# A change to a kernel

A Trainium2 kernel in Tile for eight cores. Each change is traced through the code before it is run; then its result is given, and at the end why.

## The inputs

From the reference program:

~~~python
kernel_name = 'mk_prb_d1_jaxref_r4_85c1eb'
~~~

The reference program's inputs, by name, type and shape, before any split over the cores:

~~~text
L0_attn_x: bfloat16 [4, 512, 512]
L0_attn_w_in: bfloat16 [512, 2320]
L0_attn_conv_w: bfloat16 [1280, 4]
L0_attn_conv_b: bfloat16 [1280]
L0_attn_dt_bias: bfloat16 [16]
L0_attn_A_log: bfloat16 [16]
L0_attn_D: bfloat16 [16]
L0_attn_norm_w: bfloat16 [1024]
L0_attn_w_out: bfloat16 [1024, 512]
L0_ffn_W1: bfloat16 [2048, 512]
L0_ffn_W2: bfloat16 [512, 2048]
L0_ffn_W3: bfloat16 [2048, 512]
~~~

## The kernel

This version passes the check below.

~~~python
import numpy as np
import ml_dtypes
import concourse.bass as bass
from concourse import mybir
ACT = mybir.ActivationFunctionType
ALU = mybir.AluOpType
BF = mybir.dt.bfloat16
F32 = mybir.dt.float32
GROUPS = [list(range(8))]
ALL = ("core_a", "core_b", "hbm")
def input_shard_spec():
    return {
        "L0_attn_x": (("core_a", "core_b"), None, None),
        "L0_ffn_W1": (ALL, None),
        "L0_ffn_W2": (ALL, None),
        "L0_ffn_W3": (ALL, None),
    }
def _hadamard(n):
    h = np.array([[1.0]], dtype=np.float32)
    while h.shape[0] < n:
        h = np.block([[h, h], [h, -h]])
    return h.astype(np.float32)
def kernel(tc, ins, outs):
    nc = tc.nc
    pid = nc.partition_id()
    half = pid & 1
    even = pid & 6
    x_d = ins["L0_attn_x"]
    w_in = ins["L0_attn_w_in"]
    conv_w = ins["L0_attn_conv_w"]
    conv_b = ins["L0_attn_conv_b"]
    dt_bias = ins["L0_attn_dt_bias"]
    A_log = ins["L0_attn_A_log"]
    D_d = ins["L0_attn_D"]
    norm_w = ins["L0_attn_norm_w"]
    w_out = ins["L0_attn_w_out"]
    W1 = ins["L0_ffn_W1"]
    W2 = ins["L0_ffn_W2"]
    W3 = ins["L0_ffn_W3"]
    out = outs[0]
    ti = np.arange(128)
    had = _hadamard(128)
    common = np.concatenate([np.eye(128), ti[:, None] <= ti[None, :], ti[:, None] > ti[None, :], had, -had],
                            axis=1).astype(np.float32)
    tab = np.zeros((8, 128, 642), np.float32)
    tab[:, :, 0:640] = common
    tab[1::2, :, 640:] = 1.0
    tab_d = nc.inline_tensor(tab.reshape(8 * 128, 642).astype(ml_dtypes.bfloat16), "fftab")
    from contextlib import ExitStack
    st = ExitStack()
    with st:
        P1 = st.enter_context(tc.sbuf_pool(name="p1", bufs=1))
        W = st.enter_context(tc.sbuf_pool(name="wk", bufs=3))
        PM = st.enter_context(tc.psum_pool(name="pm", bufs=6))
        PT = st.enter_context(tc.psum_pool(name="pt", bufs=2))
        def sb(shape, dt, name, tag=None):
            return P1.tile(shape, dt, name=name, tag=tag or name)
        def mm_tile():
            return PM.tile([128, 512], F32, name="mm", tag="mm")
        def tr_tile():
            return PT.tile([128, 8, 128], BF, name="tr", tag="tr")
        nc.scalar.preload_act_table_set("natural_log_exp_and_others")
        ENG = mybir.EngineType
        xt = sb([128, 2, 512], BF, "xt")
        nc.sync.dma_start(out=xt[:], in_=x_d[0, bass.ds(half * 256, 256), :].rearrange("(c p) d -> p c d", p=128))
        ctab = sb([128, 642], BF, "ctab")
        nc.sync.dma_start(out=ctab[:], in_=tab_d[bass.ds(pid * 128, 128), :])
        sm = sb([10, 896], BF, "sm")
        nc.scalar.dma_start(out=sm[:, 0:512], in_=conv_w[:, :].rearrange("(b p) k -> b (p k)", p=128))
        nc.scalar.dma_start(out=sm[:, 512:640], in_=conv_b[:].rearrange("(b p) -> b p", p=128))
        xh = sb([4, 512], BF, "xh")
        nc.scalar.dma_start(out=xh[:], in_=x_d[0, bass.ds(half * 252, 4), :])
        dtb = sb([1, 16], BF, "dtb")
        nc.gpsimd.dma_start(out=dtb[:], in_=dt_bias[:].unsqueeze(0))
        alog = sb([128, 16], BF, "alog")
        nc.gpsimd.dma_start(out=alog[:], in_=A_log[:].partition_broadcast(128))
        wi = sb([128, 4, 2320], BF, "wi")
        wv = w_in[:, :].rearrange("(k p) e -> p k e", p=128)
        nc.sync.dma_start(out=wi[:, :, 2048:2320], in_=wv[:, :, 2048:2320])
        w1n = sb([128, 2, 512], BF, "w1n")
        nc.sync.dma_start(out=w1n[:], in_=W1[:, :].rearrange("(b p) d -> p b d", p=128))
        w3n = sb([128, 2, 512], BF, "w3n")
        nc.sync.dma_start(out=w3n[:], in_=W3[:, :].rearrange("(b p) d -> p b d", p=128))
        nc.sync.dma_start(out=wi[:, :, 1024:2048], in_=wv[:, :, 1024:2048])
        w2n = sb([64, 2048], BF, "w2n")
        nc.sync.dma_start(out=w2n[:], in_=W2[:, :])
        nc.sync.dma_start(out=wi[:, :, 0:1024], in_=wv[:, :, 0:1024])
        wo = sb([128, 8, 512], BF, "wo")
        nc.sync.dma_start(out=wo[:], in_=w_out[:, :].rearrange("(b p) d -> p b d", p=128))
        idb = ctab[:, 0:128]
        Tb = ctab[:, 128:256]
        Ub = ctab[:, 256:384]
        Hb = ctab[:, 384:512]
        Hn = ctab[:, 512:640]
        hf = ctab[:, 640:641]
        Ob = sb([1, 128], BF, "Ob")
        nc.gpsimd.memset(Ob[:], 1.0)
        eps = sb([128, 4], F32, "eps")
        nc.gpsimd.memset(eps[:], 1e-5)
        mv = sb([128, 3, 2], F32, "mv")
        nc.gpsimd.memset(mv[:], 1.0)
        Of = sb([128, 128], F32, "Of")
        nc.gpsimd.memset(Of[:], 1.0)
        mhalf = sb([128, 4], F32, "mhalf")
        nc.gpsimd.memset(mhalf[:], -0.5)
        nc.gpsimd.memset(sm[:, 640:896], 0.0)
        nc.gpsimd.dma_start(out=sm[0:8, 640:768], in_=norm_w[:].rearrange("(b p) -> b p", p=128))
        dsm = sb([8, 2], BF, "dsm")
        nc.gpsimd.dma_start(out=dsm[:], in_=D_d[:].rearrange("(b q) -> b q", q=2))
        TUf = sb([128, 256], F32, "TUf")
        nc.gpsimd.tensor_copy(TUf[:], ctab[:, 128:384])
        def hv(ap):
            return ap.rearrange("p (h e) -> p h e", e=64)
        st.enter_context(tc.manual_schedule(engines={ENG.PE, ENG.Activation, ENG.DVE}))
        st6 = sb([128, 3, 6], F32, "st6")
        lnv = sb([128, 3], F32, "lnv")
        rstd = sb([128, 3], F32, "rstd")
        xn = sb([128, 2, 512], BF, "xn")
        xnh = sb([4, 512], BF, "xnh")
        def rstd_of(c, n):
            nc.scalar.activation(lnv[0:n, c:c + 1], mv[0:n, c, 1:2], ACT.Ln, bias=eps[0:n, 0:1])
            nc.scalar.activation(rstd[0:n, c:c + 1], lnv[0:n, c:c + 1], ACT.Exp, scale=-0.5)
        for c in range(2):
            nc.vector.bn_stats(st6[:, c, :], xt[:, c, :])
            nc.vector.bn_aggr(mv[:, c, :], st6[:, c, :])
            rstd_of(c, 128)
        trs = tr_tile()
        tv = trs[:].rearrange("p a b -> p (a b)")
        cwv = sm[:, 0:512].rearrange("b (p k) -> b k p", k=4)
        for k in range(4):
            nc.tensor.transpose(tv[:, k * 10:(k + 1) * 10], cwv[:, k, :], idb[0:10, 0:10])
        nc.tensor.transpose(tv[:, 40:50], sm[:, 512:640], idb[0:10, 0:10])
        cwp = sb([128, 10, 4, 2], BF, "cwp")
        cbc = sb([128, 10], F32, "cbc")
        xnT = sb([128, 4, 260], BF, "xnT")
        trx = []
        for c in range(2):
            nc.vector.tensor_scalar(xn[:, c, :], xt[:, c, :], mv[:, c, 0:1], rstd[:, c:c + 1],
                                    ALU.subtract, ALU.mult)
            if c == 0:
                nc.vector.tensor_copy(cwp[:], tv[:, 0:40].rearrange("p (k b) -> p b k", k=4).unsqueeze(3)
                                      .to_broadcast([128, 10, 4, 2]))
                nc.vector.tensor_copy(cbc[:], tv[:, 40:50])
            tr = tr_tile()
            for k in range(4):
                nc.tensor.transpose(tr[:, k, :], xn[:, c, k * 128:(k + 1) * 128], idb)
            trx.append(tr)
        nc.vector.tensor_copy(xnT[:, :, 4:132], trx[0][:, 0:4, :])
        nc.scalar.copy(xnT[:, :, 132:260], trx[1][:, 0:4, :])
        nc.vector.bn_stats(st6[0:4, 2, :], xh[:])
        nc.vector.bn_aggr(mv[0:4, 2, :], st6[0:4, 2, :])
        A128 = sb([128, 16], F32, "A128")
        nc.scalar.activation(A128[:], alog[:], ACT.Exp)
        psm = mm_tile()
        for c in range(2):
            o = psm[:, c * 16:(c + 1) * 16]
            for k in range(4):
                nc.tensor.matmul(o, lhsT=xnT[:, k, 4 + c * 128:132 + c * 128], rhs=wi[:, k, 2304:2320],
                                 start=(k == 0), stop=False)
            nc.tensor.matmul(o, lhsT=Ob[0:1, :], rhs=dtb[0:1, :], start=False, stop=True)
        dtr = sb([128, 32], F32, "dtr")
        nc.vector.tensor_copy(dtr[:], psm[:, 0:32])
        dab = sb([128, 32], F32, "dab")
        nc.scalar.activation(dab[:], dtr[:], ACT.Abs)
        nc.scalar.activation(dab[:], dab[:], ACT.Exp, scale=-1.0)
        nc.scalar.activation(dab[:], dab[:], ACT.Ln, bias=1.0)
        rstd_of(2, 4)
        rh = sb([4, 1], F32, "rh")
        mine = sb([128, 3, 1024], BF, "mine")
        wa = [sb([128, 8, 1024], BF, "wa%d" % i) for i in range(3)]
        w1a, w3a, w2a = wa
        w2v = w2a[:].rearrange("p r (j d) -> p r j d", d=64)
        xp = sb([128, 10, 260], BF, "xp")
        diag = sb([128, 10, 4, 128], BF, "diag")
        def wprep(i):
            src = (w1n, w3n)[i]
            tr = tr_tile()
            for k in range(4):
                for b in range(2):
                    nc.tensor.transpose(tr[:, 2 * k + b, :], src[:, b, k * 128:(k + 1) * 128], idb)
            return tr[:].rearrange("p a b -> p (a b)")
        def proj(b):
            pm = mm_tile()
            for k in range(4):
                nc.tensor.matmul(pm[:, 0:260], lhsT=wi[:, k, 1024 + b * 128:1152 + b * 128], rhs=xnT[:, k, :],
                                 start=(k == 0), stop=(k == 3))
            nc.vector.tensor_copy(xp[:, b, :], pm[:, 0:260])
        def mkdiag(b0, n):
            m = 4 * n
            nc.vector.tensor_tensor(
                diag[:, b0:b0 + n, :, :].rearrange("p b k (e t) -> p (b k) e t", t=2),
                idb.rearrange("p (e t) -> p e t", t=2).unsqueeze(1).to_broadcast([128, m, 64, 2]),
                cwp[:, b0:b0 + n, :, :].rearrange("p b k t -> p (b k) t").unsqueeze(2).to_broadcast([128, m, 64, 2]),
                ALU.mult)
        t1 = wprep(0)
        nc.scalar.copy(mine[:, 0, :], t1)
        dt = sb([128, 2, 16], F32, "dt")
        dtf = dt[:].rearrange("p c h -> p (c h)")
        nc.vector.scalar_tensor_tensor(dtf, dtr[:], 0.0, dab[:], ALU.max, ALU.add)
        dtA = sb([128, 2, 16], F32, "dtA")
        nc.vector.scalar_tensor_tensor(dtA[:], dt[:], -1.0,
                                       A128[:].unsqueeze(1).to_broadcast([128, 2, 16]), ALU.mult, ALU.mult)
        dtAf = dtA[:].rearrange("p c h -> p (c h)")
        dtAp = sb([128, 32, 2], BF, "dtAp")
        nc.vector.tensor_copy(dtAp[:], dtAf.unsqueeze(2).to_broadcast([128, 32, 2]))
        nc.vector.tensor_tensor(rh[:], rstd[0:4, 2:3], hf[0:4, :], ALU.mult)
        nc.vector.tensor_scalar(xnh[:], xh[:], mv[0:4, 2, 0:1], rh[:], ALU.subtract, ALU.mult)
        tr = tr_tile()
        for k in range(4):
            nc.tensor.transpose(tr[:, k, 0:4], xnh[:, k * 128:(k + 1) * 128], idb[0:4, 0:4])
        nc.vector.tensor_copy(xnT[:, :, 0:4], tr[:, 0:4, 0:4])
        R = sb([128, 2, 16, 128], BF, "R")
        Lm = sb([128, 2, 16, 128], BF, "Lm")
        def mkR(c, h0, n):
            nc.vector.tensor_tensor(
                R[:, c, h0:h0 + n, :].rearrange("p h (e t) -> p h e t", t=2),
                Tb.rearrange("p (e t) -> p e t", t=2).unsqueeze(1).to_broadcast([128, n, 64, 2]),
                dtAp[:, c * 16 + h0:c * 16 + h0 + n, :].unsqueeze(2).to_broadcast([128, n, 64, 2]), ALU.mult)
        def expL(c, g):
            pm = mm_tile()
            nc.tensor.matmul(pm[:], lhsT=Ub, rhs=R[:, c, 4 * g:4 * g + 4, :].rearrange("p h l -> p (h l)"),
                             start=True, stop=True)
            nc.scalar.activation(Lm[:, c, 4 * g:4 * g + 4, :].rearrange("p h l -> p (h l)"), pm[:], ACT.Exp)
        dec = sb([128, 96], F32, "dec")
        cdec = dec[:, 32:64].rearrange("p (c h) -> p c h", c=2)
        El = dec[:, 64:96].rearrange("p (c h) -> p c h", c=2)
        mkR(0, 0, 8)
        nc.tensor.matmul(psm[:, 32:64], lhsT=TUf[:, 128:256], rhs=dtAf, start=True, stop=True)
        nc.tensor.matmul(psm[:, 64:96], lhsT=Of[:], rhs=dtAf, start=True, stop=True)
        nc.tensor.matmul(psm[:, 96:128], lhsT=TUf[:, 0:128], rhs=dtAf, start=True, stop=True)
        nc.scalar.activation(dec[:], psm[:, 32:128], ACT.Exp)
        mkR(0, 8, 8)
        proj(8)
        expL(0, 0)
        expL(0, 1)
        proj(9)
        mkR(1, 0, 8)
        expL(0, 2)
        expL(0, 3)
        mkR(1, 8, 8)
        proj(0)
        expL(1, 0)
        expL(1, 1)
        mkdiag(8, 2)
        proj(1)
        expL(1, 2)
        expL(1, 3)
        mkdiag(0, 2)
        t3 = wprep(1)
        nc.scalar.copy(mine[:, 1, :], t3)
        proj(2)
        dtp = sb([128, 32, 2], BF, "dtp")
        nc.vector.tensor_copy(dtp[:], dtf.unsqueeze(2).to_broadcast([128, 32, 2]))
        ddp = sb([128, 32, 2], BF, "ddp")
        nc.vector.tensor_tensor(ddp[:], dec[:, 0:32].unsqueeze(2).to_broadcast([128, 32, 2]),
                                dtf.unsqueeze(2).to_broadcast([128, 32, 2]), ALU.mult)
        proj(3)
        mkdiag(2, 3)
        proj(4)
        proj(5)
        mkdiag(5, 3)
        xc = sb([128, 10, 256], BF, "xc")
        def conv(b):
            pm = mm_tile()
            for k in range(4):
                nc.tensor.matmul(pm[:, 0:256], lhsT=diag[:, b, k, :], rhs=xp[:, b, 1 + k:257 + k],
                                 start=(k == 0), stop=(k == 3))
            nc.scalar.activation(xc[:, b, :], pm[:, 0:256], ACT.Silu, bias=cbc[:, b:b + 1])
        zs = sb([128, 2, 1024], BF, "zs")
        def zproj(c, j):
            pm = mm_tile()
            for k in range(4):
                nc.tensor.matmul(pm[:], lhsT=xnT[:, k, 4 + c * 128:132 + c * 128],
                                 rhs=wi[:, k, j * 512:(j + 1) * 512], start=(k == 0), stop=(k == 3))
            nc.scalar.activation(zs[:, c, j * 512:(j + 1) * 512], pm[:], ACT.Silu)
        Xt = sb([128, 2, 1024], BF, "Xt")
        Xd = sb([128, 2, 1024], BF, "Xd")
        Xdd = sb([128, 2, 1024], BF, "Xdd")
        stf = sb([128, 1024], F32, "stf")
        tmp = sb([128, 1024], F32, "tmp")
        sout = sb([128, 1024], BF, "sout")
        def xtok(j):
            tr = tr_tile()
            for c in range(2):
                for b in range(4):
                    nc.tensor.transpose(tr[:, 4 * c + b, :], xc[:, 4 * j + b, c * 128:(c + 1) * 128], idb)
            nc.scalar.copy(Xt[:, :, j * 512:(j + 1) * 512], tr[:].rearrange("p (c b) e -> p c (b e)", c=2))
        def scale_tok(dst, j, f):
            for c in range(2):
                js = slice(j * 512, (j + 1) * 512)
                nc.vector.tensor_tensor(
                    dst[:, c, js].rearrange("p (h e t) -> p h e t", h=8, t=2),
                    Xt[:, c, js].rearrange("p (h e t) -> p h e t", h=8, t=2),
                    f[:, c * 16 + 8 * j:c * 16 + 8 * j + 8, :].unsqueeze(2).to_broadcast([128, 8, 32, 2]), ALU.mult)
        def state(j):
            js = slice(j * 512, (j + 1) * 512)
            pa = mm_tile()
            nc.tensor.matmul(pa[:], lhsT=Btok[:, 0, :], rhs=Xdd[:, 0, js], start=True, stop=True)
            pb = mm_tile()
            nc.tensor.matmul(pb[:], lhsT=Btok[:, 1, :], rhs=Xdd[:, 1, js], start=True, stop=True)
            nc.scalar.copy(stf[:, js], pa[:])
            nc.vector.tensor_tensor(hv(tmp[:, js]), hv(pa[:]),
                                    cdec[:, 1, 8 * j:8 * j + 8].unsqueeze(2).to_broadcast([128, 8, 64]), ALU.mult)
            nc.vector.tensor_tensor(sout[:, js], tmp[:, js], pb[:], ALU.add)
        nc.vector.tensor_copy(sm[0:8, 768:896].rearrange("b (q e) -> b q e", q=2),
                              dsm[:].unsqueeze(2).to_broadcast([8, 2, 64]))
        tr = tr_tile()
        tv = tr[:].rearrange("p a b -> p (a b)")
        for k in range(2):
            nc.tensor.transpose(tv[:, k * 10:10 + k * 10], sm[:, 640 + k * 128:768 + k * 128], idb[0:10, 0:10])
        nwD = sb([128, 20], F32, "nwD")
        nc.vector.tensor_copy(nwD[:], tv[:, 0:20])
        dgD = sb([128, 8, 128], BF, "dgD")
        for b in range(8):
            nc.gpsimd.tensor_scalar(dgD[:, b, :], idb, nwD[:, 10 + b:11 + b], None, ALU.mult)
        for b in range(8):
            nc.gpsimd.tensor_scalar(wo[:, b, :], wo[:, b, :], nwD[:, b:b + 1], None, ALU.mult)
        rr = sb([128, 2, 512], BF, "rr")
        nc.gpsimd.tensor_tensor(rr[:], xt[:], xn[:], ALU.add)
        conv(8)
        proj(6)
        conv(9)
        proj(7)
        conv(0)
        pg = mm_tile()
        for c in range(2):
            nc.tensor.matmul(pg[:, c * 128:(c + 1) * 128], lhsT=xc[:, 8, c * 128:(c + 1) * 128],
                             rhs=xc[:, 9, c * 128:(c + 1) * 128], start=True, stop=True)
        Gm = sb([128, 2, 128], BF, "Gm")
        nc.vector.tensor_tensor(Gm[:], pg[:, 0:256].rearrange("p (c l) -> p c l", c=2),
                                Tb.unsqueeze(1).to_broadcast([128, 2, 128]), ALU.mult)
        conv(1)
        conv(2)
        conv(3)
        Btok = sb([128, 2, 128], BF, "Btok")
        tr = tr_tile()
        for c in range(2):
            nc.tensor.transpose(tr[:, c, :], xc[:, 8, c * 128:(c + 1) * 128], idb)
        nc.vector.tensor_copy(Btok[:], tr[:, 0:2, :])
        conv(4)
        xtok(0)
        conv(5)
        scale_tok(Xdd, 0, ddp)
        conv(6)
        conv(7)
        state(0)
        zproj(0, 0)
        xtok(1)
        scale_tok(Xdd, 1, ddp)
        zproj(0, 1)
        tr = tr_tile()
        trv = tr[:].rearrange("p a b -> p (a b)")
        for j in range(16):
            nc.tensor.transpose(trv[:, j * 64:(j + 1) * 64], w2n[:, j * 128:(j + 1) * 128], idb[0:64, 0:64])
        w2t = sb([128, 1024], BF, "w2t")
        nc.scalar.copy(w2t[:], trv)
        zproj(1, 0)
        state(1)
        sh = sb([128, 8, 1024], BF, "sh")
        with tc.collective(replica_groups=GROUPS, shared_outs=[sh[:]], sems=1, stream="s") as cc:
            inc = cc.remote_dma_broadcast_einops(sh[:], sout[:], remote_sem=cc.sems[0], repeat="R p f -> S p R f")
            cc.wait_inc(cc.sems[0], inc, acquire=[sh[:]])
        zproj(1, 1)
        ta = sb([128, 1024], BF, "ta")
        tb = sb([128, 1024], BF, "tb")
        for g in range(2):
            pm = mm_tile()
            nc.tensor.matmul(pm[:], lhsT=Hb, rhs=w2t[:, 0:512], start=True, stop=False)
            nc.tensor.matmul(pm[:], lhsT=(Hb, Hn)[g], rhs=w2t[:, 512:1024], start=False, stop=True)
            nc.scalar.activation(ta[:, g * 512:(g + 1) * 512], pm[:], ACT.Copy, scale=float(1.0 / np.sqrt(2048.0)))
        scale_tok(Xd, 0, dtp)
        scale_tok(Xd, 1, dtp)
        for src, dst, s in ((ta[:], tb[:], 256), (tb[:], ta[:], 128), (ta[:], mine[:, 2, :], 64)):
            n = 1024 // (2 * s)
            sv = src.rearrange("p (n t s) -> p n t s", n=n, t=2)
            dv = dst.rearrange("p (n t s) -> p n t s", n=n, t=2)
            nc.vector.tensor_tensor(dv[:, :, 0, :], sv[:, :, 0, :], sv[:, :, 1, :], ALU.add)
            nc.vector.tensor_tensor(dv[:, :, 1, :], sv[:, :, 0, :], sv[:, :, 1, :], ALU.subtract)
        with tc.collective(replica_groups=GROUPS, shared_outs=[w[:] for w in wa], sems=3, stream="w") as cc:
            incs = [cc.remote_dma_broadcast_einops(wa[i][:], mine[:, i, :], remote_sem=cc.sems[i],
                                                   repeat="R p f -> S p R f") for i in range(3)]
            for i in range(3):
                cc.wait_inc(cc.sems[i], incs[i], acquire=[wa[i][:]])
        hT = sb([128, 16, 256], BF, "hT", "R")
        def ffn_up(r):
            pg1 = mm_tile()
            pu = mm_tile()
            for pp, w in ((pg1, w1a), (pu, w3a)):
                for i in range(2):
                    for k in range(4):
                        nc.tensor.matmul(pp[:, i * 256:(i + 1) * 256],
                                         lhsT=w[:, r, k * 256 + i * 128:k * 256 + i * 128 + 128],
                                         rhs=xnT[:, k, 4:260], start=(k == 0), stop=(k == 3))
            sg = W.tile([128, 512], BF, name="sg", tag="sg")
            nc.scalar.activation(sg[:], pg1[:], ACT.Silu)
            nc.vector.tensor_tensor(hT[:, 2 * r:2 * r + 2, :].rearrange("p a b -> p (a b)"), pu[:], sg[:], ALU.mult)
        for c in range(2):
            ffn_up(c)
            nc.vector.tensor_tensor(Lm[:, c, :, :], Lm[:, c, :, :],
                                    Gm[:, c, :].unsqueeze(1).to_broadcast([128, 16, 128]), ALU.mult)
        ffn_up(2)
        S0 = sb([128, 1024], BF, "S0")
        S1 = sb([128, 1024], BF, "S1")
        nc.vector.tensor_scalar(S0[:], sh[:, bass.ds(even, 1), :].rearrange("p a f -> p (a f)"), hf[:], None, ALU.mult)
        nc.vector.tensor_tensor(hv(tmp[:]), hv(S0[:]), cdec[:, 0, :].unsqueeze(2).to_broadcast([128, 16, 64]), ALU.mult)
        nc.vector.tensor_tensor(S1[:], tmp[:], stf[:], ALU.add)
        y = sb([128, 2, 1024], BF, "y", "w2n")
        t = sb([128, 2, 1024], BF, "t", "Xt")
        ssq = sb([128, 2], F32, "ssq")
        rs2 = sb([128, 2], F32, "rs2")
        junk = sb([128, 1024], BF, "junk", "ta")
        yT = sb([128, 8, 256], BF, "yT", "Xdd")
        def yoff(c, j):
            js = slice(j * 512, (j + 1) * 512)
            pm = mm_tile()
            nc.tensor.matmul(pm[:], lhsT=xc[:, 9, c * 128:(c + 1) * 128], rhs=(S0, S1)[c][:, js],
                             start=True, stop=True)
            nc.vector.tensor_tensor(hv(t[:, c, js]), hv(pm[:]),
                                    El[:, c, 8 * j:8 * j + 8].unsqueeze(2).to_broadcast([128, 8, 64]), ALU.mult)
        def yloc(c, j):
            pm = mm_tile()
            for b in range(4):
                nc.tensor.matmul(pm[:, b * 128:(b + 1) * 128], lhsT=xc[:, 4 * j + b, c * 128:(c + 1) * 128],
                                 rhs=dgD[:, 4 * j + b, :], start=(b == 0), stop=False)
            for h in range(8):
                hh = 8 * j + h
                nc.tensor.matmul(pm[:, h * 64:(h + 1) * 64], lhsT=Lm[:, c, hh, :],
                                 rhs=Xd[:, c, hh * 64:(hh + 1) * 64], start=False, stop=False)
            return pm
        def yadd(c, j, pm):
            js = slice(j * 512, (j + 1) * 512)
            nc.tensor.matmul(pm[:], lhsT=idb, rhs=t[:, c, js], start=False, stop=True)
            nc.vector.tensor_tensor(y[:, c, js], pm[:], zs[:, c, js], ALU.mult)
        def ynorm(c):
            nc.scalar.activation(junk[:], y[:, c, :], ACT.Square, accum_out=ssq[:, c:c + 1])
            nc.vector.scalar_tensor_tensor(ssq[:, c:c + 1], ssq[:, c:c + 1], 1.0 / 1024.0, eps[:, 0:1],
                                           ALU.mult, ALU.add)
            nc.gpsimd.tensor_tensor(rs2[:, c:c + 1], ssq[:, c:c + 1], mhalf[:, 0:1], ALU.pow)
        def ytr(c):
            nc.vector.tensor_scalar(y[:, c, :], y[:, c, :], rs2[:, c:c + 1], None, ALU.mult)
            tr = tr_tile()
            for b in range(8):
                nc.tensor.transpose(tr[:, b, :], y[:, c, b * 128:(b + 1) * 128], idb)
            nc.scalar.copy(yT[:, :, c * 128:(c + 1) * 128], tr[:])
        yoff(0, 0)
        yoff(0, 1)
        ya = yloc(0, 0)
        yb = yloc(0, 1)
        ffn_up(3)
        yadd(0, 0, ya)
        yadd(0, 1, yb)
        ynorm(0)
        yoff(1, 0)
        yoff(1, 1)
        ya = yloc(1, 0)
        yb = yloc(1, 1)
        ffn_up(4)
        yadd(1, 0, ya)
        yadd(1, 1, yb)
        ynorm(1)
        ffn_up(5)
        ytr(0)
        ffn_up(6)
        ytr(1)
        ffn_up(7)
        oo = sb([128, 2, 512], BF, "oo")
        ev = sb([128, 2, 8, 512], BF, "ev", "sh")
        for c in range(2):
            cs = slice(c * 128, (c + 1) * 128)
            pm = mm_tile()
            for b in range(8):
                nc.tensor.matmul(pm[:], lhsT=yT[:, b, cs], rhs=wo[:, b, :], start=(b == 0), stop=False)
            for b in range(16):
                nc.tensor.matmul(pm[:], lhsT=hT[:, b, cs], rhs=w2v[:, :, b, :], start=False, stop=(b == 15))
            nc.vector.tensor_tensor(oo[:, c, :], pm[:], rr[:, c, :], ALU.add)
        with tc.collective(replica_groups=GROUPS, shared_outs=[ev[:]], sems=2, stream="o") as cc:
            incs = [cc.remote_dma_broadcast_einops(ev[:, c, :, :], oo[:, c, :], remote_sem=cc.sems[c],
                                                   repeat="R p f -> S p R f") for c in range(2)]
            for c in range(2):
                cc.wait_inc(cc.sems[c], incs[c], acquire=[ev[:, c, :, :]])
        ov = out[:, :, :].rearrange("b (h c p) d -> p c (b h) d", h=2, c=2, p=128)
        for c in range(2):
            nc.sync.dma_start(out=ov[:, c], in_=ev[:, c, :, :])
~~~

## The check

Each version is built for the chip and then run in the instruction-level simulator with its race detector on. The run must end, and the outputs must be finite and agree with the reference within bounds. A version can fail by a data race, a semaphore race, a deadlock, NaN or inf, wrong values, a read of memory that it has not written, or a refusal by the build. The simulator fills memory that was never written with NaN and refuses most reads of bytes that still belong to an earlier tile. Tile gives a tile its slot at its first write; tiles of one tag take their slots in the order in which the code first writes them, while other ready work may be reordered; a deadlock over slots is found when the kernel is built.

## Change 1, to the kernel above

~~~diff
--- before.py
+++ after.py
@@ -95,6 +95,8 @@
         hf = ctab[:, 640:641]
         Ob = sb([1, 128], BF, "Ob")
         nc.gpsimd.memset(Ob[:], 1.0)
+        wrm = sb([128, 128], BF, "wrm")
+        nc.gpsimd.memset(wrm[:], 0.0)
         eps = sb([128, 4], F32, "eps")
         nc.gpsimd.memset(eps[:], 1e-5)
         mv = sb([128, 3, 2], F32, "mv")
@@ -109,9 +111,15 @@
         nc.gpsimd.dma_start(out=dsm[:], in_=D_d[:].rearrange("(b q) -> b q", q=2))
         TUf = sb([128, 256], F32, "TUf")
         nc.gpsimd.tensor_copy(TUf[:], ctab[:, 128:384])
+        nc.gpsimd.tensor_copy(sm[0:8, 768:896].rearrange("b (q e) -> b q e", q=2),
+                              dsm[:].unsqueeze(2).to_broadcast([8, 2, 64]))
         def hv(ap):
             return ap.rearrange("p (h e) -> p h e", e=64)
         st.enter_context(tc.manual_schedule(engines={ENG.PE, ENG.Activation, ENG.DVE}))
+        wps = mm_tile()
+        def warm(n):
+            for _ in range(n):
+                nc.tensor.matmul(wps[:, 0:128], lhsT=wrm[:], rhs=wrm[:], start=True, stop=True)
         st6 = sb([128, 3, 6], F32, "st6")
         lnv = sb([128, 3], F32, "lnv")
         rstd = sb([128, 3], F32, "rstd")
@@ -124,6 +132,7 @@
             nc.vector.bn_stats(st6[:, c, :], xt[:, c, :])
             nc.vector.bn_aggr(mv[:, c, :], st6[:, c, :])
             rstd_of(c, 128)
+        warm(16)
         trs = tr_tile()
         tv = trs[:].rearrange("p a b -> p (a b)")
         cwv = sm[:, 0:512].rearrange("b (p k) -> b k p", k=4)
@@ -131,7 +140,8 @@
             nc.tensor.transpose(tv[:, k * 10:(k + 1) * 10], cwv[:, k, :], idb[0:10, 0:10])
         nc.tensor.transpose(tv[:, 40:50], sm[:, 512:640], idb[0:10, 0:10])
         cwp = sb([128, 10, 4, 2], BF, "cwp")
-        cbc = sb([128, 10], F32, "cbc")
+        cbc = sb([128, 50], F32, "cbc")
+        warm(10)
         xnT = sb([128, 4, 260], BF, "xnT")
         trx = []
         for c in range(2):
@@ -140,17 +150,18 @@
             if c == 0:
                 nc.vector.tensor_copy(cwp[:], tv[:, 0:40].rearrange("p (k b) -> p b k", k=4).unsqueeze(3)
                                       .to_broadcast([128, 10, 4, 2]))
-                nc.vector.tensor_copy(cbc[:], tv[:, 40:50])
+                nc.vector.tensor_copy(cbc[:], tv[:, 0:50])
             tr = tr_tile()
             for k in range(4):
                 nc.tensor.transpose(tr[:, k, :], xn[:, c, k * 128:(k + 1) * 128], idb)
             trx.append(tr)
+        A128 = sb([128, 16], F32, "A128")
+        nc.scalar.activation(A128[:], alog[:], ACT.Exp)
         nc.vector.tensor_copy(xnT[:, :, 4:132], trx[0][:, 0:4, :])
         nc.scalar.copy(xnT[:, :, 132:260], trx[1][:, 0:4, :])
         nc.vector.bn_stats(st6[0:4, 2, :], xh[:])
         nc.vector.bn_aggr(mv[0:4, 2, :], st6[0:4, 2, :])
-        A128 = sb([128, 16], F32, "A128")
-        nc.scalar.activation(A128[:], alog[:], ACT.Exp)
+        rstd_of(2, 4)
         psm = mm_tile()
         for c in range(2):
             o = psm[:, c * 16:(c + 1) * 16]
@@ -164,8 +175,9 @@
         nc.scalar.activation(dab[:], dtr[:], ACT.Abs)
         nc.scalar.activation(dab[:], dab[:], ACT.Exp, scale=-1.0)
         nc.scalar.activation(dab[:], dab[:], ACT.Ln, bias=1.0)
-        rstd_of(2, 4)
         rh = sb([4, 1], F32, "rh")
+        nc.vector.tensor_tensor(rh[:], rstd[0:4, 2:3], hf[0:4, :], ALU.mult)
+        nc.vector.tensor_scalar(xnh[:], xh[:], mv[0:4, 2, 0:1], rh[:], ALU.subtract, ALU.mult)
         mine = sb([128, 3, 1024], BF, "mine")
         wa = [sb([128, 8, 1024], BF, "wa%d" % i) for i in range(3)]
         w1a, w3a, w2a = wa
@@ -179,12 +191,12 @@
                 for b in range(2):
                     nc.tensor.transpose(tr[:, 2 * k + b, :], src[:, b, k * 128:(k + 1) * 128], idb)
             return tr[:].rearrange("p a b -> p (a b)")
-        def proj(b):
+        def proj(b, act=False):
             pm = mm_tile()
             for k in range(4):
                 nc.tensor.matmul(pm[:, 0:260], lhsT=wi[:, k, 1024 + b * 128:1152 + b * 128], rhs=xnT[:, k, :],
                                  start=(k == 0), stop=(k == 3))
-            nc.vector.tensor_copy(xp[:, b, :], pm[:, 0:260])
+            (nc.scalar.copy if act else nc.vector.tensor_copy)(xp[:, b, :], pm[:, 0:260])
         def mkdiag(b0, n):
             m = 4 * n
             nc.vector.tensor_tensor(
@@ -194,6 +206,10 @@
                 ALU.mult)
         t1 = wprep(0)
         nc.scalar.copy(mine[:, 0, :], t1)
+        tr = tr_tile()
+        for k in range(4):
+            nc.tensor.transpose(tr[:, k, 0:4], xnh[:, k * 128:(k + 1) * 128], idb[0:4, 0:4])
+        nc.vector.tensor_copy(xnT[:, :, 0:4], tr[:, 0:4, 0:4])
         dt = sb([128, 2, 16], F32, "dt")
         dtf = dt[:].rearrange("p c h -> p (c h)")
         nc.vector.scalar_tensor_tensor(dtf, dtr[:], 0.0, dab[:], ALU.max, ALU.add)
@@ -203,12 +219,6 @@
         dtAf = dtA[:].rearrange("p c h -> p (c h)")
         dtAp = sb([128, 32, 2], BF, "dtAp")
         nc.vector.tensor_copy(dtAp[:], dtAf.unsqueeze(2).to_broadcast([128, 32, 2]))
-        nc.vector.tensor_tensor(rh[:], rstd[0:4, 2:3], hf[0:4, :], ALU.mult)
-        nc.vector.tensor_scalar(xnh[:], xh[:], mv[0:4, 2, 0:1], rh[:], ALU.subtract, ALU.mult)
-        tr = tr_tile()
-        for k in range(4):
-            nc.tensor.transpose(tr[:, k, 0:4], xnh[:, k * 128:(k + 1) * 128], idb[0:4, 0:4])
-        nc.vector.tensor_copy(xnT[:, :, 0:4], tr[:, 0:4, 0:4])
         R = sb([128, 2, 16, 128], BF, "R")
         Lm = sb([128, 2, 16, 128], BF, "Lm")
         def mkR(c, h0, n):
@@ -225,47 +235,59 @@
         cdec = dec[:, 32:64].rearrange("p (c h) -> p c h", c=2)
         El = dec[:, 64:96].rearrange("p (c h) -> p c h", c=2)
         mkR(0, 0, 8)
+        proj(8)
         nc.tensor.matmul(psm[:, 32:64], lhsT=TUf[:, 128:256], rhs=dtAf, start=True, stop=True)
         nc.tensor.matmul(psm[:, 64:96], lhsT=Of[:], rhs=dtAf, start=True, stop=True)
         nc.tensor.matmul(psm[:, 96:128], lhsT=TUf[:, 0:128], rhs=dtAf, start=True, stop=True)
         nc.scalar.activation(dec[:], psm[:, 32:128], ACT.Exp)
         mkR(0, 8, 8)
-        proj(8)
         expL(0, 0)
         expL(0, 1)
+        trn = tr_tile()
+        tvn = trn[:].rearrange("p a b -> p (a b)")
+        for k in range(2):
+            nc.tensor.transpose(tvn[:, k * 10:10 + k * 10], sm[:, 640 + k * 128:768 + k * 128], idb[0:10, 0:10])
+        nwD = sb([128, 20], F32, "nwD")
+        mkR(1, 0, 8)
+        nc.vector.tensor_copy(nwD[:], tvn[:, 0:20])
         proj(9)
-        mkR(1, 0, 8)
         expL(0, 2)
         expL(0, 3)
         mkR(1, 8, 8)
         proj(0)
+        mkdiag(8, 2)
         expL(1, 0)
         expL(1, 1)
-        mkdiag(8, 2)
         proj(1)
         expL(1, 2)
         expL(1, 3)
         mkdiag(0, 2)
+        for b in range(4, 8):
+            for k in range(4):
+                nc.gpsimd.tensor_scalar(diag[:, b, k, :], idb, cbc[:, k * 10 + b:k * 10 + b + 1], None, ALU.mult)
+        proj(2, True)
         t3 = wprep(1)
-        nc.scalar.copy(mine[:, 1, :], t3)
-        proj(2)
+        proj(3, True)
+        mkdiag(2, 2)
         dtp = sb([128, 32, 2], BF, "dtp")
         nc.vector.tensor_copy(dtp[:], dtf.unsqueeze(2).to_broadcast([128, 32, 2]))
         ddp = sb([128, 32, 2], BF, "ddp")
         nc.vector.tensor_tensor(ddp[:], dec[:, 0:32].unsqueeze(2).to_broadcast([128, 32, 2]),
                                 dtf.unsqueeze(2).to_broadcast([128, 32, 2]), ALU.mult)
-        proj(3)
-        mkdiag(2, 3)
-        proj(4)
-        proj(5)
-        mkdiag(5, 3)
         xc = sb([128, 10, 256], BF, "xc")
         def conv(b):
             pm = mm_tile()
             for k in range(4):
                 nc.tensor.matmul(pm[:, 0:256], lhsT=diag[:, b, k, :], rhs=xp[:, b, 1 + k:257 + k],
                                  start=(k == 0), stop=(k == 3))
-            nc.scalar.activation(xc[:, b, :], pm[:, 0:256], ACT.Silu, bias=cbc[:, b:b + 1])
+            nc.scalar.activation(xc[:, b, :], pm[:, 0:256], ACT.Silu, bias=cbc[:, 40 + b:41 + b])
+        dgD = sb([128, 8, 128], BF, "dgD")
+        for b in range(8):
+            nc.gpsimd.tensor_scalar(dgD[:, b, :], idb, nwD[:, 10 + b:11 + b], None, ALU.mult)
+        for b in range(8):
+            nc.gpsimd.tensor_scalar(wo[:, b, :], wo[:, b, :], nwD[:, b:b + 1], None, ALU.mult)
+        rr = sb([128, 2, 512], BF, "rr")
+        nc.gpsimd.tensor_tensor(rr[:], xt[:], xn[:], ALU.add)
         zs = sb([128, 2, 1024], BF, "zs")
         def zproj(c, j):
             pm = mm_tile()
@@ -302,41 +324,33 @@
             nc.vector.tensor_tensor(hv(tmp[:, js]), hv(pa[:]),
                                     cdec[:, 1, 8 * j:8 * j + 8].unsqueeze(2).to_broadcast([128, 8, 64]), ALU.mult)
             nc.vector.tensor_tensor(sout[:, js], tmp[:, js], pb[:], ALU.add)
-        nc.vector.tensor_copy(sm[0:8, 768:896].rearrange("b (q e) -> b q e", q=2),
-                              dsm[:].unsqueeze(2).to_broadcast([8, 2, 64]))
-        tr = tr_tile()
-        tv = tr[:].rearrange("p a b -> p (a b)")
-        for k in range(2):
-            nc.tensor.transpose(tv[:, k * 10:10 + k * 10], sm[:, 640 + k * 128:768 + k * 128], idb[0:10, 0:10])
-        nwD = sb([128, 20], F32, "nwD")
-        nc.vector.tensor_copy(nwD[:], tv[:, 0:20])
-        dgD = sb([128, 8, 128], BF, "dgD")
-        for b in range(8):
-            nc.gpsimd.tensor_scalar(dgD[:, b, :], idb, nwD[:, 10 + b:11 + b], None, ALU.mult)
-        for b in range(8):
-            nc.gpsimd.tensor_scalar(wo[:, b, :], wo[:, b, :], nwD[:, b:b + 1], None, ALU.mult)
-        rr = sb([128, 2, 512], BF, "rr")
-        nc.gpsimd.tensor_tensor(rr[:], xt[:], xn[:], ALU.add)
         conv(8)
+        proj(4)
+        conv(9)
+        proj(5)
+        conv(0)
         proj(6)
-        conv(9)
-        proj(7)
-        conv(0)
         pg = mm_tile()
         for c in range(2):
             nc.tensor.matmul(pg[:, c * 128:(c + 1) * 128], lhsT=xc[:, 8, c * 128:(c + 1) * 128],
                              rhs=xc[:, 9, c * 128:(c + 1) * 128], start=True, stop=True)
+        conv(1)
+        proj(7)
+        conv(2)
+        Btok = sb([128, 2, 128], BF, "Btok")
+        tr = tr_tile()
+        for c in range(2):
+            nc.tensor.transpose(tr[:, c, :], xc[:, 8, c * 128:(c + 1) * 128], idb)
+        conv(3)
+        nc.scalar.copy(mine[:, 1, :], t3)
         Gm = sb([128, 2, 128], BF, "Gm")
         nc.vector.tensor_tensor(Gm[:], pg[:, 0:256].rearrange("p (c l) -> p c l", c=2),
                                 Tb.unsqueeze(1).to_broadcast([128, 2, 128]), ALU.mult)
-        conv(1)
-        conv(2)
-        conv(3)
-        Btok = sb([128, 2, 128], BF, "Btok")
-        tr = tr_tile()
-        for c in range(2):
-            nc.tensor.transpose(tr[:, c, :], xc[:, 8, c * 128:(c + 1) * 128], idb)
         nc.vector.tensor_copy(Btok[:], tr[:, 0:2, :])
+        def mkM(c):
+            nc.vector.tensor_tensor(Lm[:, c, :, :], Lm[:, c, :, :],
+                                    Gm[:, c, :].unsqueeze(1).to_broadcast([128, 16, 128]), ALU.mult)
+        mkM(0)
         conv(4)
         xtok(0)
         conv(5)
@@ -346,6 +360,7 @@
         state(0)
         zproj(0, 0)
         xtok(1)
+        scale_tok(Xd, 0, dtp)
         scale_tok(Xdd, 1, ddp)
         zproj(0, 1)
         tr = tr_tile()
@@ -368,19 +383,8 @@
             nc.tensor.matmul(pm[:], lhsT=Hb, rhs=w2t[:, 0:512], start=True, stop=False)
             nc.tensor.matmul(pm[:], lhsT=(Hb, Hn)[g], rhs=w2t[:, 512:1024], start=False, stop=True)
             nc.scalar.activation(ta[:, g * 512:(g + 1) * 512], pm[:], ACT.Copy, scale=float(1.0 / np.sqrt(2048.0)))
-        scale_tok(Xd, 0, dtp)
+        mkM(1)
         scale_tok(Xd, 1, dtp)
-        for src, dst, s in ((ta[:], tb[:], 256), (tb[:], ta[:], 128), (ta[:], mine[:, 2, :], 64)):
-            n = 1024 // (2 * s)
-            sv = src.rearrange("p (n t s) -> p n t s", n=n, t=2)
-            dv = dst.rearrange("p (n t s) -> p n t s", n=n, t=2)
-            nc.vector.tensor_tensor(dv[:, :, 0, :], sv[:, :, 0, :], sv[:, :, 1, :], ALU.add)
-            nc.vector.tensor_tensor(dv[:, :, 1, :], sv[:, :, 0, :], sv[:, :, 1, :], ALU.subtract)
-        with tc.collective(replica_groups=GROUPS, shared_outs=[w[:] for w in wa], sems=3, stream="w") as cc:
-            incs = [cc.remote_dma_broadcast_einops(wa[i][:], mine[:, i, :], remote_sem=cc.sems[i],
-                                                   repeat="R p f -> S p R f") for i in range(3)]
-            for i in range(3):
-                cc.wait_inc(cc.sems[i], incs[i], acquire=[wa[i][:]])
         hT = sb([128, 16, 256], BF, "hT", "R")
         def ffn_up(r):
             pg1 = mm_tile()
@@ -394,11 +398,21 @@
             sg = W.tile([128, 512], BF, name="sg", tag="sg")
             nc.scalar.activation(sg[:], pg1[:], ACT.Silu)
             nc.vector.tensor_tensor(hT[:, 2 * r:2 * r + 2, :].rearrange("p a b -> p (a b)"), pu[:], sg[:], ALU.mult)
-        for c in range(2):
-            ffn_up(c)
-            nc.vector.tensor_tensor(Lm[:, c, :, :], Lm[:, c, :, :],
-                                    Gm[:, c, :].unsqueeze(1).to_broadcast([128, 16, 128]), ALU.mult)
+        ffn_up(0)
+        ffn_up(1)
+        for src, dst, s in ((ta[:], tb[:], 256), (tb[:], ta[:], 128), (ta[:], mine[:, 2, :], 64)):
+            n = 1024 // (2 * s)
+            sv = src.rearrange("p (n t s) -> p n t s", n=n, t=2)
+            dv = dst.rearrange("p (n t s) -> p n t s", n=n, t=2)
+            nc.vector.tensor_tensor(dv[:, :, 0, :], sv[:, :, 0, :], sv[:, :, 1, :], ALU.add)
+            nc.vector.tensor_tensor(dv[:, :, 1, :], sv[:, :, 0, :], sv[:, :, 1, :], ALU.subtract)
+        with tc.collective(replica_groups=GROUPS, shared_outs=[w[:] for w in wa], sems=3, stream="w") as cc:
+            incs = [cc.remote_dma_broadcast_einops(wa[i][:], mine[:, i, :], remote_sem=cc.sems[i],
+                                                   repeat="R p f -> S p R f") for i in range(3)]
+            for i in range(3):
+                cc.wait_inc(cc.sems[i], incs[i], acquire=[wa[i][:]])
         ffn_up(2)
+        ffn_up(3)
         S0 = sb([128, 1024], BF, "S0")
         S1 = sb([128, 1024], BF, "S1")
         nc.vector.tensor_scalar(S0[:], sh[:, bass.ds(even, 1), :].rearrange("p a f -> p (a f)"), hf[:], None, ALU.mult)
@@ -436,8 +450,9 @@
             nc.vector.scalar_tensor_tensor(ssq[:, c:c + 1], ssq[:, c:c + 1], 1.0 / 1024.0, eps[:, 0:1],
                                            ALU.mult, ALU.add)
             nc.gpsimd.tensor_tensor(rs2[:, c:c + 1], ssq[:, c:c + 1], mhalf[:, 0:1], ALU.pow)
+        def yscale(c):
+            nc.vector.tensor_scalar(y[:, c, :], y[:, c, :], rs2[:, c:c + 1], None, ALU.mult)
         def ytr(c):
-            nc.vector.tensor_scalar(y[:, c, :], y[:, c, :], rs2[:, c:c + 1], None, ALU.mult)
             tr = tr_tile()
             for b in range(8):
                 nc.tensor.transpose(tr[:, b, :], y[:, c, b * 128:(b + 1) * 128], idb)
@@ -446,23 +461,24 @@
         yoff(0, 1)
         ya = yloc(0, 0)
         yb = yloc(0, 1)
-        ffn_up(3)
+        ffn_up(4)
         yadd(0, 0, ya)
         yadd(0, 1, yb)
-        ynorm(0)
         yoff(1, 0)
         yoff(1, 1)
+        ynorm(0)
         ya = yloc(1, 0)
         yb = yloc(1, 1)
-        ffn_up(4)
+        yscale(0)
+        ffn_up(5)
         yadd(1, 0, ya)
         yadd(1, 1, yb)
+        ytr(0)
         ynorm(1)
-        ffn_up(5)
-        ytr(0)
+        yscale(1)
         ffn_up(6)
+        ffn_up(7)
         ytr(1)
-        ffn_up(7)
         oo = sb([128, 2, 512], BF, "oo")
         ev = sb([128, 2, 8, 512], BF, "ev", "sh")
         for c in range(2):
~~~

### Trace

1. The hunks, in order.
   - `wrm` [128,128] BF is added with a GpSimd memset. It takes 256 bytes per partition.
   - The `sm[0:8, 768:896]` broadcast of `dsm` moves from Vector to GpSimd and earlier.
   - `wps` (tag `mm`) and `warm(n)` are added, and `warm(16)` and `warm(10)` are called.
   - `cbc` grows from 10 to 50 columns. The copy into it takes `tv[:, 0:50]`.
   - `A128`, `rstd_of(2, 4)`, `rh`, `xnh` and the halo transpose into `xnT[:, :, 0:4]` move earlier.
   - `proj` gains `act`, and its copy may run on ScalarE.
   - `proj(8)` moves before the three `psm` decay matmuls. The `nwD` transposes move up into `trn`.
   - `diag` blocks 4 to 7 are built on GpSimd from `cbc`. `mkdiag` keeps blocks 8-9, 0-1 and 2-3.
   - The `conv` bias becomes `cbc[:, 40 + b:41 + b]`. `dgD`, the `wo` scaling and `rr` move up.
   - `proj(4..7)` interleave with the convs. `Btok`'s transposes move up and the copy of `t3` moves down. `mkM(0)` and `mkM(1)` replace the `Lm` multiplies.
   - `ffn_up(0)` and `ffn_up(1)` are placed before the Hadamard steps and the `w` collective. `ffn_up(2)` and `ffn_up(3)` follow it.
   - The tail has `yscale` split from `ytr`, and `ffn_up`, `ynorm` and `ytr` reordered.

2. Does `warm` hold a PSUM slot too long? `wps` is the first `mm` tile. Its last access is in `warm(10)`, before `psm`. `wrm` is memset in full before the first warm matmul. Both operands are BF in SBUF, and the output is 128 fp32 columns of one bank. `psm` takes a second slot, and `wps` is free after its last matmul.

3. Does the wider `cbc` read defined PSUM? The four transposes write columns 0:10, 10:20, 20:30 and 30:40, and the fifth writes 40:50. All 50 are written before `nc.vector.tensor_copy(cbc[:], tv[:, 0:50])`. The bias moves to 40+b, which matches. GpSimd reads `cbc[:, k * 10 + b:k * 10 + b + 1]`: for b=4, k=0 it is column 4, and for b=7, k=3 it is column 37, the tap k of block b. All operands are SBUF, so the Trainium skill's statement on the PSUM page that GpSimd cannot touch PSUM is respected.

4. Is every `diag` block written before its conv? `mkdiag(8, 2)` writes 8-9, `mkdiag(0, 2)` 0-1, `mkdiag(2, 2)` 2-3, and GpSimd 4-7. Each precedes its conv in the code, as do `proj(8)`, `proj(9)`, `proj(0)` to `proj(3)`. `proj(4)` to `proj(7)` come with `conv(8)` to `conv(1)`, ahead of `conv(4)`. All ten blocks are covered.

5. Is the halo present before `proj(8)`? `rstd_of(2, 4)` follows the `bn_aggr` of row 2, `rh` follows it, `xnh` follows `rh`, and the transpose and copy to `xnT[:, :, 0:4]` come after `t1`'s copy. `proj(8)` now follows `mkR(0, 0, 8)`, which is later still. `xnT` is complete.

6. The `tr` tag has two slots: `trs`, `trx[0]`, `trx[1]`, `t1`, the halo tile, `trn`, `t3`, `Btok`'s tile, `xtok(0)`.
   - `trx[1]` needs `trs` read: the `cwp` and `cbc` copies stand before the second `xn` on Vector.
   - `trn` needs `t1` or the halo tile copied, and `t3` needs one more of `t1`, the halo tile and `trn` copied. All three copies are earlier in the code.
   - While `t3` is held, `Btok`'s tile is allocated, in the slot of `trn`, which was read by the `nwD` copy.
   - `xtok(0)` needs `t3`'s slot or that of `Btok`'s tile. `nc.scalar.copy(mine[:, 1, :], t3)` stands after `conv(3)` and before it on ScalarE.
   No cycle appears.

7. The `mm` tag has six slots. `pg` stays live over `conv(1)`, `proj(7)`, `conv(2)` and `conv(3)`, so five tiles at most. `Gm` on Vector comes after the `proj(7)` copy, and that copy does not need `Gm`. In the tail `ya`, `yb`, `pg1` and `pu` are four, with two freed by the `yoff` multiplies. No cycle.

8. `sm[0:8, 768:896]` on GpSimd follows the memset of `sm[:, 640:896]` and the `dsm` load. The GpSimd page of the Trainium skill warns that consecutive Pool instructions are not a barrier between cores. Here each core reads and writes its own partitions, and Tile tracks the dependency. `trn` reads all of `sm[:, 640:896]` afterwards.

9. Space: the large tiles sum to about 201,460 bytes and the small ones to about 4,600, near 206,060 of the about 208 KiB usable. Growth is 256+160 bytes. The margin is about 6.9 KB.

10. Now the moved reads of `wa`. Who writes `w1a` and `w3a` before their first read? `wa = [sb([128, 8, 1024], BF, "wa%d" % i) for i in range(3)]` only declares them, with tags of their own. The sole writer is
   `cc.remote_dma_broadcast_einops(wa[i][:], mine[:, i, :], remote_sem=cc.sems[i], ...)`
   and the sole ordering point is `cc.wait_inc(cc.sems[i], incs[i], acquire=[wa[i][:]])`. In the version before, both stood ahead of every `ffn_up`. After the change the code order is `ffn_up(0)`, `ffn_up(1)`, the Hadamard steps, the collective, `ffn_up(2)`.

11. `ffn_up(0)` by hand: r=0, first matmul has i=0, k=0, `lhsT=w[:, r, k * 256 + i * 128:...]` = `w1a[:, 0, 0:128]`. `ffn_up(1)` reads `w1a[:, 1, 0:128]` first, and its last read, i=1, k=3, is `w3a[:, 1, 896:1024]`. Could a dependency make these wait for the collective? Tile tracks accesses in the order of the code. At this read no write to the tile exists, so there is no read-after-write edge. The collective coming later gets a write-after-read edge instead, which points the wrong way. PE is also under `manual_schedule`, so its instructions keep the written order.

12. Does some other tile's write under the same tag give `wa0` bytes? The tags `wa0`, `wa1` and `wa2` occur nowhere else, and no memset touches them. A tile gets its slot at its first write, and at the first matmul of `ffn_up(0)` that write has not occurred. So this is a read of a never-written tile, on every schedule and every core. If bytes were assigned anyway, they would hold the NaN fill and `hT[:, 0:2, :]` would be NaN. The read itself is met before any NaN in an output.

13. The remaining moves, briefly.
   - `mkM(0)` follows `Gm` and all four `expL(0, g)`. `mkM(1)` likewise follows the `expL(1, g)`. Both precede `yloc`.
   - `scale_tok(Xd, 0, dtp)` follows `xtok(0)`.
   - `hT` takes `R`'s slot at 8192 bytes each, after all `expL`.
   - `junk` takes `ta`'s slot after the Hadamard reads, which precede `ynorm(0)`.
   - `yscale(c)` follows `ynorm(c)` and precedes `ytr(c)`.
   These close.

14. Weighing: steps 2 to 9 and 13 close. Step 12 is certain and does not depend on timing. The forecast is that the check fails by a read of memory never written, namely `w1a` in `ffn_up(0)`. NaN spreading from the same read is the nearest alternative form.

Verdict before the run: it reads memory that it has not written, or goes out of bounds (chance of passing: 3 in 100).

### Result

The version read memory that it had not written, or went out of bounds.

~~~text
concourse.bass_interp.WorkerFailure: Worker process crashed during simulation: 1 (exit code 1), 2 (exit code 1), 3 (exit code 1), 4 (exit code 1), 5 (exit code 1), 6 (exit code 1), 7 (exit code 1), 8 (exit code 1)
Worker 1 raised RuntimeError: Attempt to read data for sbuf tensor wa0_252 (id: 38) accessed memory that's uninitialized
(The other workers' errors are in this exception's `raised`, and on stderr.)
~~~

## Trying a fix

Step 12 found it: `wa0_252` in the message is `wa0`, that is `w1a`, read by `ffn_up(0)` before its only writer. The repair must trace that broadcast and its `wait_inc` before every `ffn_up`; `ffn_up(1)` has the same slip and moves too, also curing `w3a`.

~~~diff
--- before.py
+++ after.py
@@ -399,6 +399,4 @@
             nc.scalar.activation(sg[:], pg1[:], ACT.Silu)
             nc.vector.tensor_tensor(hT[:, 2 * r:2 * r + 2, :].rearrange("p a b -> p (a b)"), pu[:], sg[:], ALU.mult)
-        ffn_up(0)
-        ffn_up(1)
         for src, dst, s in ((ta[:], tb[:], 256), (tb[:], ta[:], 128), (ta[:], mine[:, 2, :], 64)):
             n = 1024 // (2 * s)
@@ -412,4 +410,6 @@
             for i in range(3):
                 cc.wait_inc(cc.sems[i], incs[i], acquire=[wa[i][:]])
+        ffn_up(0)
+        ffn_up(1)
         ffn_up(2)
         ffn_up(3)
~~~

All eight `ffn_up` calls now follow `acquire=[wa[i][:]]`, so each read of `w1a` and `w3a` waits for the announced counts. No tile is added, so the space total stays. Each `ffn_up` takes two of six `mm` slots, and its own activation and multiply free them. `hT` still takes the slot of `R` after the last `expL`. The remaining risk is a fault elsewhere in the large change that the early stop hid. Chance of passing: 87 in 100.

The patched version passed the check.

The run confirms that with both calls behind the collective nothing more is reported in the simulator; the patched version was not run on a chip. The two edits were run together only. The patch cures the fault and gives up the early placement of `ffn_up(0)` and `ffn_up(1)`, which now stand behind the Hadamard steps. Another place to mend is the collective: `mine[:, 0, :]` and `mine[:, 1, :]` are ready earlier, so `w1a` and `w3a` could be sent ahead.

## Why change 1 failed

`cc.wait_inc` executes nothing by default: it makes this core's later reads and writes of the `acquire=` buffers wait for the count. A read traced before it does not wait for the count, and here, traced ahead of the send too, it has no data either. That rule comes from the tools' source. Before the change, the collective stood ahead of every `ffn_up`.

By the code a chip would be harmed too (not run): the matmuls would multiply by whatever bytes lie in the slot, so `hT[:, 0:4, :]` would be wrong.

The trace in hindsight. Steps 10 to 12 decided it. The pass settles the doubts of steps 2 to 9 and 13 for the simulator, since the patched version keeps their lines.

Step 7 is false in "so five tiles at most": that counts only `pg`, `conv(1)`, `proj(7)`, `conv(2)` and `conv(3)`. The tiles of `conv(0)` and `proj(6)`, opened before `pg`, may still await their reads by ScalarE and Vector, so the bound is the pool's six. Its "No cycle" stands by the pass.

Step 9 recounts to about 206,044 bytes before padding, in line with its 206,060. The NaN of step 12 is conditional and was not run.

To carry over. When consumers move across a collective, check for each received tile that its send and `cc.wait_inc` stand before the first read in the code, because of the accesses to the `acquire=` buffers only the later ones wait for the count; where one source is ready later than the others, the collective can be split.
